# A change to a kernel

A Trainium2 kernel in Tile for eight cores. Each change is traced through the code before it is run; then its result is given, and at the end why.

## The inputs

From the reference program:

~~~python
kernel_name = 'mk_conv_preact_d1_conv_nhwc16_r2_6c1e6b'
_drawn_inputs = setup_float32
def setup_float32(seed: int=0):
    np.random.seed(seed)
    _w = jnp.asarray
    def _rec_inputs():
        import jax
        import jax.numpy as jnp
        _gk = jax.random.key(0)
        x = -0.0002928 + 1 * jax.random.normal(jax.random.fold_in(_gk, 1), (8, 256, 32, 16), jnp.float32)
        return x
    x = _rec_inputs()
    def _L0_conv_setup():
        import jax, jax.numpy as jnp
        import numpy as np
        B, S, C_IN, M = (8, 256, 32, 16)
        C_OUT, N_HEADS = (32, 8)
        C_H = C_OUT * N_HEADS
        def _mv_linear(x, W, b):
            return jnp.einsum('oc,bscm->bsom', W, x) + b[None, None, :, None]
        key = jax.random.key(0)
        ks = jax.random.split(key, 9)
        scale = 0.02
        return {'x': jax.random.normal(ks[0], (B, S, C_IN, M), dtype=jnp.float32), 'Wq': jax.random.normal(ks[1], (C_H, C_IN), dtype=jnp.float32) * scale, 'bq': jnp.zeros((C_H,), dtype=jnp.float32), 'Wk': jax.random.normal(ks[2], (C_H, C_IN), dtype=jnp.float32) * scale, 'bk': jnp.zeros((C_H,), dtype=jnp.float32), 'Wv': jax.random.normal(ks[3], (C_H, C_IN), dtype=jnp.float32) * scale, 'bv': jnp.zeros((C_H,), dtype=jnp.float32), 'Wo': jax.random.normal(ks[4], (C_OUT, C_H), dtype=jnp.float32) * scale, 'bo': jnp.zeros((C_OUT,), dtype=jnp.float32)}
    _L0_conv_all = _L0_conv_setup()
    _L0_conv_in = {k: v for k, v in _L0_conv_all.items() if k in ('Wq', 'bq', 'Wk', 'bk', 'Wv', 'bv', 'Wo', 'bo')}
    del _L0_conv_all
    return {'x': x, 'L0_conv_Wq': _L0_conv_in['Wq'], 'L0_conv_bq': _L0_conv_in['bq'], 'L0_conv_Wk': _L0_conv_in['Wk'], 'L0_conv_bk': _L0_conv_in['bk'], 'L0_conv_Wv': _L0_conv_in['Wv'], 'L0_conv_bv': _L0_conv_in['bv'], 'L0_conv_Wo': _L0_conv_in['Wo'], 'L0_conv_bo': _L0_conv_in['bo']}
def setup_float32(seed=0):
    import zlib
    import numpy as np
    out = dict(_drawn_inputs(seed))
    spreads = {'L0_conv_bq': (0.0, 0.388),
     'L0_conv_bk': (0.0, 0.338),
     'L0_conv_bv': (0.0, 0.1),
     'L0_conv_bo': (0.0, 0.1)}
    factors = {'L0_conv_Wq': 8.0, 'L0_conv_Wk': 3.111}
    for name, (base, spread) in spreads.items():
        noise = np.random.default_rng([zlib.crc32(name.encode()), seed]).standard_normal(out[name].shape)
        drawn = base * np.exp(spread * noise) if base else spread * noise
        out[name] = jnp.asarray(drawn.astype(out[name].dtype))
    for name, factor in factors.items():
        out[name] = (out[name] * factor).astype(out[name].dtype)
    return out
def setup_inputs():
    return {k: jnp.asarray(v).astype(jnp.bfloat16) for k, v in setup_float32(0).items()}
~~~

## The kernel

This version passes the check below.

~~~python
from contextlib import ExitStack
import concourse.bass as bass
import concourse.tile as tile
from concourse import mybir
from concourse.libnrt import PhysicalAddress
from concourse.masks import make_identity
from concourse.replica_groups import get_dma_mask_from_physical, logical_to_physical_core_id
BF = mybir.dt.bfloat16
F32 = mybir.dt.float32
I32 = mybir.dt.int32
ALU = mybir.AluOpType
ACT = mybir.ActivationFunctionType
AX = mybir.AxisListType
ENG = mybir.EngineType
EPS = 1e-5
ORDER = """
sum0 sq0 dupk sum1 sq1 dupq st0s st1s msq0 sq2 wqt cen0 v0 wkt sq3 sum23 gra0 av0 wqT1 msq1 cen1 wkT
v1 stat23 sq6 gmm0 av1 wqT0 va23 gra1 tmm0 vb23.D sq7 vc23.D gmm1 wot tev0.A vd23.P sum47 tmm1 pow23
sq4 qk0a sq5 wotc.D qk0b max0a tev1.A qk1 n2.P max0b stat47 exp0a qk2 n3.D va47 exp0b max1 vb47.P
gram2 qk3 vc47.P gm2 vd47.P exp1 max2 pow47 tm2 xt0 max3 te2.A xe0.D n6.P exp2 qk4 n4.D r0.D qk5
n5.D n7.P max4 exp3 gram4 qk6 gm4 max5 cs0 exp4 gram6 r1.P tm4 max6 qk7 exp5 gm6 dupv te4.D cs1 xt2
exp6 csc0 max7 qk8 wos0.P tm6 xe2.D r2.P exp7 max8 wf0 qk9 wb0 qk10 te6.A open r3.D max9 cs2 exp8
fin0 cs3 max10 xt4 exp9 csc1 qk11 y0 wos1.P xe4.D qk12 max11 send0 exp10 wf1 r4.D wb1 cs4 max12
exp11 fin1 qk13 y1 rcvx0 qk14 wos2.D exp12 ilx0.P r5.D max13 wf2 cs5 qk15 wos3.D exp13 wb2 max14
fin2 rcvy0 wf3 stx0 xt6 send1 wb3 ily0.A y2 send2 rcvx1 r6.D max15 rcvy1 cs6 ilx1.P exp14 fin3 sty0
ily1.D wos4.D sty1 exp15 y3 wf4 ra7 xe6.D rcvx2 csa7 stx1 send3 wb4 il2.A fin4 rb7 wos5.D y4 csb7
wf5 rcvx3 wos6.D send4 wb5 st2 wf6 il3.D fin5 wb6 y5 send5 st3 fin6 il4.A y6 send6 ila5.D ilb5.A st4
ila6.D ilb6.A sta6 stb6
"""
def input_shard_spec():
    return {"x": (None, None, None, ("core_a", "core_b", "hbm"))}
class CopyOnAct:
    def __init__(self, nc):
        self.tensor_copy = nc.scalar.copy
def kernel(tc, ins, outs):
    nc = tc.nc
    x, out = ins["x"], outs[0]
    Wq, Wk, Wv, Wo = (ins["L0_conv_W" + k] for k in "qkvo")
    bq, bk, bv, bo = (ins["L0_conv_b" + k] for k in "qkvo")
    NB = 8
    groups = [(0, 2, (0, 1)), (2, 4, (0, 1)), (4, 5, (0, 1)), (5, 6, (0, 1)), (6, 7, (0, 1)), (7, 8, (0,)), (7, 8, (1,))]
    lo_of, hi_of, ms_of = zip(*groups)
    group_of = {(b, m): gi for gi, (lo, hi, ms) in enumerate(groups) for b in range(lo, hi) for m in ms}
    width = [(hi - lo) * len(ms) for lo, hi, ms in groups]
    with (
        tc.sbuf_pool(name="const", bufs=1) as cp,
        tc.sbuf_pool(name="work", bufs=2) as wp,
        tc.psum_pool(name="pqk", bufs=4) as pqk,
        tc.psum_pool(name="pg", bufs=1) as ppg,
        tc.psum_pool(name="pt", bufs=1) as ppt,
        tc.psum_pool(name="pc", bufs=2) as ppc,
        tc.manual_schedule(engines={ENG.PE, ENG.Activation, ENG.DVE, ENG.Pool, ENG.SP}),
        ExitStack() as stack,
    ):
        x_sb = cp.tile([128, NB, 2, 64], BF, name="x_sb")
        xv = x.rearrange("b (p s) c m -> p b (s c m)", p=128)
        x_dst = x_sb[:].rearrange("p b s f -> p b (s f)")
        wq_in = cp.tile([128, 2, 32], BF, name="wq_in")
        wk_in = cp.tile([128, 2, 32], BF, name="wk_in")
        wv_in = cp.tile([128, 2, 32], BF, name="wv_in")
        wo_in = cp.tile([32, 256], BF, name="wo_in")
        bv_in = cp.tile([128, 2], BF, name="bv_in")
        bo_own = cp.tile([66, 2, 32], BF, name="bo_own")
        warm = cp.tile([1, 2], F32, name="warm")
        wview = lambda w: w.rearrange("(h p) c -> p h c", h=2)
        rows = lambda v, n: v[None, :].to_broadcast([n, 256])
        nc.vector.memset(warm[:], 0.0)
        wkT = cp.tile([66, 256], BF, name="wkT")
        wqT = cp.tile([66, 2, 256], BF, name="wqT")
        blank = cp.tile([128, 512 * max(width)], BF, name="blank")
        nc.vector.memset(wqT[64:66], 0.0)
        nc.vector.memset(bo_own[:], 0.0)
        nc.scalar.activation(out=warm[:, 1:2], in_=warm[:, 0:1], func=ACT.Exp)
        nc.sync.dma_start(out=x_dst[:, 0:2], in_=xv[:, 0:2])
        nc.sync.dma_start(out=wk_in[:], in_=wview(Wk))
        nc.sync.dma_start(out=wq_in[:], in_=wview(Wq))
        nc.sync.dma_start(out=x_dst[:, 2:4], in_=xv[:, 2:4])
        nc.sync.dma_start(out=wkT[64:66], in_=rows(bk, 2))
        nc.sync.dma_start(out=x_dst[:, 4:8], in_=xv[:, 4:8])
        for m in range(2):
            nc.sync.dma_start(out=wqT[64 + m : 65 + m, m], in_=rows(bq, 1))
        nc.sync.dma_start(out=wv_in[:], in_=wview(Wv))
        nc.sync.dma_start(out=wo_in[:], in_=Wo[:, :])
        nc.sync.dma_start(out=bv_in[:], in_=bv.rearrange("(h p) -> p h", h=2))
        for m in range(2):
            nc.sync.dma_start(out=bo_own[64 + m : 65 + m, m], in_=bo[None, :])
        par = cp.tile([66, 66], I32, name="par")
        nc.gpsimd.iota(par[:], pattern=[[1, 66]], base=0, channel_multiplier=1)
        ident = cp.tile([128, 128], BF, name="ident")
        make_identity(nc, ident[:])
        nc.gpsimd.memset(blank[:].bitcast(F32), 0.0)
        avg = cp.tile([128, 128], F32, name="avg")
        nc.vector.memset(avg[:], 1.0 / 16384.0)
        xc = cp.tile([128, NB, 2, 66], BF, name="xc")
        nc.vector.memset(xc[:, :, :, 64:66], 1.0)
        par2 = cp.tile([66, 66], I32, name="par2")
        nc.vector.tensor_scalar(par2[:], par[:], 1, None, op0=ALU.bitwise_and)
        mask = cp.tile([66, 66], F32, name="mask")
        nc.vector.tensor_scalar(mask[:], par2[:], -1.0, 1.0, op0=ALU.mult, op1=ALU.add)
        mone = cp.tile([128, 4], F32, name="mone")
        nc.vector.memset(mone[:], -1.0)
        mhalf = cp.tile([128, NB], F32, name="mhalf")
        nc.vector.memset(mhalf[:], -0.5)
        avs = [cp.tile([66, 1], F32, name=f"av{b}") for b in range(2)]
        for t in avs:
            nc.vector.memset(t[64:66], 1.0)
        y_all = [cp.tile([128, 8, 64 * w], BF, name=f"y_all{gi}") for gi, w in enumerate(width)]
        for t, w in zip(y_all, width):
            nc.sync.dma_start(out=t[:].rearrange("p r f -> p (r f)"), in_=blank[:, 0 : 512 * w])
        junk = cp.tile([128, NB, 128], BF, name="junk")
        st = cp.tile([128, 2, NB], F32, name="st")
        rstd = cp.tile([128, NB], F32, name="rstd")
        v0s = [cp.tile([128, 1], F32, name=f"v0_{b}") for b in range(2)]
        def squares(b):
            nc.scalar.activation(
                out=junk[:, b], in_=x_sb[:, b].rearrange("p s f -> p (s f)"), func=ACT.Square,
                accum_out=st[:, 1, b : b + 1],
            )
        def row_sums(lo, hi):
            nc.vector.tensor_reduce(
                out=st[:, 0, lo:hi], in_=x_sb[:, lo:hi].rearrange("p b s f -> p b (s f)"), axis=AX.X, op=ALU.add
            )
        def stats_pe(lo, hi):
            ps = ppc.tile([128, 2, hi - lo], F32, name="pc")
            nc.tensor.matmul(ps[:], avg[:], st[:, :, lo:hi], start=True, stop=True)
            return ps
        def dup(w_in, w2):
            for h in range(2):
                nc.gpsimd.tensor_copy(
                    out=w2[:, h, 0:64].rearrange("p (c m) -> p c m", m=2),
                    in_=w_in[:, h].unsqueeze(2).to_broadcast([128, 32, 2]),
                )
        def dup_v():
            for m in range(2):
                nc.gpsimd.tensor_copy(out=wv2[:, :, m, m:64:2], in_=wv_in[:])
                nc.gpsimd.tensor_copy(out=wv2[:, :, m, 64 + m], in_=bv_in[:])
        wk2 = cp.tile([128, 2, 64], BF, name="wk2")
        wq2 = cp.tile([128, 2, 64], BF, name="wq2")
        def weight_T(w2):
            ps = pqk.tile([64, 256], BF, name="qk")
            for h in range(2):
                nc.tensor.transpose(ps[:, h * 128 : (h + 1) * 128], w2[:, h, :], ident[:])
            return ps[:]
        wv2 = cp.tile([128, 2, 2, 66], BF, name="wv2")
        nc.gpsimd.memset(wv2[:], 0.0)
        woT = cp.tile([128, 2, 32], BF, name="woT")
        t_sbs, xcTs, pgs, gms, pts, ptxs, stash = {}, {}, {}, {}, {}, {}, {}
        def centre(b, M):
            nc.vector.tensor_scalar(xc[:, b, :, 0:64], x_sb[:, b], M, None, op0=ALU.subtract)
        def normalize(b, eng):
            eng.tensor_scalar(
                xc[:, b, :, 0:64], x_sb[:, b], ms[:, 0, b : b + 1], rstd[:, b : b + 1],
                op0=ALU.subtract, op1=ALU.mult,
            )
        def gram1(pg, i, b):
            for s in range(2):
                a = xc[:, b, s, :]
                nc.tensor.matmul(pg[:, i], a, a, start=(s == 0), stop=(s == 1))
        def gram(b0):
            pg = ppg.tile([66, 2, 66], F32, name="pg")
            for i in range(2):
                gram1(pg, i, b0 + i)
            pgs[b0] = pg
        def gm_stage(b0):
            gm = wp.tile([66, 2, 66], BF, name="gm")
            nc.vector.tensor_tensor(
                out=gm[:], in0=pgs[b0][:], in1=mask[:].unsqueeze(1).to_broadcast([66, 2, 66]), op=ALU.mult
            )
            gms[b0] = gm
        def tm_stage(b0):
            pts[b0] = ppt.tile([66, 2, 256], F32, name="pt")
            for i in range(2):
                nc.tensor.matmul(pts[b0][:, i], gms[b0][:, i], wkT[:], start=True, stop=True)
        def t_evac(b0, eng):
            pt = pts[b0]
            t_sb = wp.tile([66, 2, 256], BF, name="t_sb", bufs=3)
            eng.tensor_copy(out=t_sb[:], in_=pt[:])
            for i in range(2):
                t_sbs[b0 + i] = t_sb[:, i]
        def xcT_pe(b0):
            ptx = ppg.tile([66, 2, 2, 128], BF, name="pg")
            for i in range(2):
                for s in range(2):
                    nc.tensor.transpose(ptx[:, i, s], xc[:, b0 + i, s, :], ident[:])
            ptxs[b0] = ptx
        def xcT_evac(b0, eng):
            xcT = wp.tile([66, 2, 2, 128], BF, name="xcT", bufs=4)
            if b0 == 0:
                for i in range(2):
                    if eng is nc.vector:
                        eng.tensor_scalar(xcT[:, i], ptxs[0][:, i], avs[i][:], None, op0=ALU.mult)
                    else:
                        nc.scalar.activation(out=xcT[:, i], in_=ptxs[0][:, i], func=ACT.Copy, scale=avs[i][:])
            else:
                eng.tensor_copy(out=xcT[:], in_=ptxs[b0][:])
            for i in range(2):
                xcTs[b0 + i] = xcT[:, i]
        def wo_transpose():
            stash["wot"] = ps = ppc.tile([128, 2, 32], BF, name="pc")
            wo_v = wo_in[:].rearrange("o (h p) -> o h p", h=2)
            for h in range(2):
                nc.tensor.transpose(ps[:, h], wo_v[:, h], ident[0:32, 0:32])
        ms = cp.tile([128, 2, NB], F32, name="ms")
        sq = cp.tile([128, NB], F32, name="sq")
        vv = cp.tile([128, NB], F32, name="vv")
        def var_a(ps, lo, hi):
            nc.vector.tensor_copy(out=ms[:, :, lo:hi], in_=ps[:])
        def var_b(lo, hi, eng):
            eng.tensor_tensor(out=sq[:, lo:hi], in0=ms[:, 0, lo:hi], in1=ms[:, 0, lo:hi], op=ALU.mult)
        def var_c(lo, hi, eng):
            eng.tensor_tensor(out=vv[:, lo:hi], in0=ms[:, 1, lo:hi], in1=sq[:, lo:hi], op=ALU.subtract)
        def var_d(lo, hi, eng):
            eng.tensor_scalar(vv[:, lo:hi], vv[:, lo:hi], 0.0, EPS, op0=ALU.max, op1=ALU.add)
        def rstd_of(lo, hi):
            nc.gpsimd.tensor_tensor(out=rstd[:, lo:hi], in0=vv[:, lo:hi], in1=mhalf[:, lo:hi], op=ALU.pow)
        qks, nms, es, rss = {}, {}, {}, {}
        def qk_stage(u):
            b, m = divmod(u, 2)
            qk = pqk.tile([128, 2, 256], F32, name="qk")
            dst = [qk[:, h] for h in range(2)]
            qks[u] = [(qk, 2), dst]
            for h in range(2):
                nc.tensor.matmul(
                    dst[h], wqT[:, m, h * 128 : (h + 1) * 128], t_sbs[b], start=True, stop=True
                )
        def max_half(u, i):
            qk, w = qks[u][i]
            nm = wp.tile([128, w], F32, name=f"nm{w}", bufs=4)
            nc.vector.tensor_reduce(out=nm[:], in_=qk[:], axis=AX.X, op=ALU.max, negate=True)
            nms.setdefault(u, []).extend(nm[:, i : i + 1] for i in range(w))
        def max_stage(u):
            max_half(u, 0)
        def exp_half(u, h):
            b, m = divmod(u, 2)
            j = 2 * m + h
            if j == 0:
                es[b] = wp.tile([128, 4, 256], BF, name="e", bufs=3)
                rss[b] = wp.tile([128, 4], F32, name="rs", bufs=3)
            nc.scalar.activation(
                out=es[b][:, j], in_=qks[u][-1][h], func=ACT.Exp, bias=nms[u][h],
                accum_out=rss[b][:, j : j + 1],
            )
        def exp_stage(u):
            for h in range(2):
                exp_half(u, h)
        pcs, woss, wbs, rs, cs_sbs = {}, {}, {}, {}, {}
        def r_stage(b, ms=(0, 1), eng=nc.vector):
            n = 2 * len(ms)
            rt = wp.tile([128, n], BF, name=f"r{n}")
            with nc.allow_low_precision("softmax weights feed a bf16 matmul"):
                if eng is nc.vector:
                    eng.reciprocal(out=rt[:], in_=rss[b][:, 2 * ms[0] : 2 * ms[0] + n])
                else:
                    eng.tensor_tensor(out=rt[:], in0=rss[b][:], in1=mone[:], op=ALU.pow)
            for m in ms:
                rs[b, m] = rt[:, 2 * (m - ms[0]) : 2 * (m - ms[0]) + 2]
        def colsum_stage(b, ms=(0, 1)):
            gi = group_of[b, ms[0]]
            if gi not in pcs:
                if ms == (1,):
                    pcs[gi] = pqk.tile([128, 512], F32, name="qk")
                else:
                    pcs[gi] = ppc.tile([128, 512], F32, name="pc")
            cs = pcs[gi][:, 0 : 2 * width[gi]].rearrange("p (b m k) -> p b m k", m=len(ms), k=2)
            for i, m in enumerate(ms):
                for k in range(2):
                    for h in range(2):
                        nc.tensor.matmul(
                            cs[:, b - lo_of[gi], i, k : k + 1], es[b][:, 2 * m + h, k * 128 : (k + 1) * 128],
                            rs[b, m][:, h : h + 1], start=(h == 0), stop=(h == 1),
                        )
        def cs_copy(gi):
            cs_sbs[gi] = wp.tile([128, 2 * width[gi]], F32, name="cs_sb")
            nc.vector.tensor_copy(out=cs_sbs[gi][:], in_=pcs[gi][:, 0 : 2 * width[gi]])
        def wos_stage(gi):
            w = width[gi]
            wos = wp.tile([128, w, 2, 32], BF, name=f"wos{w}")
            eng, cs = nc.vector, pcs[gi][:, 0 : 2 * w]
            if gi in cs_sbs:
                eng, cs = nc.gpsimd, cs_sbs[gi][:]
            eng.tensor_tensor(
                out=wos[:],
                in0=woT[:].unsqueeze(1).to_broadcast([128, w, 2, 32]),
                in1=cs.rearrange("p (a k) -> p a k", k=2).unsqueeze(3).to_broadcast([128, w, 2, 32]),
                op=ALU.mult,
            )
            woss[gi] = wos
        def wf_of(gi):
            return pcs[gi][0:66, 16 : 16 + 32 * width[gi]]
        def wf_stage(gi):
            lo, hi, ms = groups[gi]
            wf = wf_of(gi).rearrange("p (b m o) -> p b m o", b=hi - lo, m=len(ms))
            wos = woss[gi][:].rearrange("p (b m) k o -> p b m k o", m=len(ms))
            for i, m in enumerate(ms):
                for k in range(2):
                    nc.tensor.matmul(wf[:, :, i], wv2[:, k, m, :], wos[:, :, i, k], start=(k == 0), stop=(k == 1))
        def wb_stage(gi):
            lo, hi, ms = groups[gi]
            n, k = hi - lo, len(ms)
            wb = wp.tile([66, n, 32, k], BF, name=f"wb{n * k}")
            wf = wf_of(gi).rearrange("p (b m o) -> p b m o", b=n, m=k)
            wbv = wb[:].rearrange("p b o m -> p b m o")
            bias = bo_own[:, ms[0] : ms[0] + k]
            nc.vector.tensor_tensor(
                out=wbv, in0=wf, in1=bias.unsqueeze(1).to_broadcast([66, n, k, 32]), op=ALU.add
            )
            wbs[gi] = wb
        def fin_of(gi):
            n = hi_of[gi] - lo_of[gi]
            return pcs[gi][:, 144 : 144 + 64 * width[gi]].rearrange("p (b s f) -> p b s f", b=n, s=2)
        def fin_stage(gi):
            fin, wb = fin_of(gi), wbs[gi]
            for i in range(hi_of[gi] - lo_of[gi]):
                for s in range(2):
                    nc.tensor.matmul(
                        fin[:, i, s], xcTs[lo_of[gi] + i][:, s], wb[:, i].rearrange("p o m -> p (o m)"),
                        start=True, stop=True,
                    )
        def y_stage(gi):
            lo, hi, ms = groups[gi]
            n = hi - lo
            xs = x_sb[:, lo:hi]
            if len(ms) == 1:
                xs = xs.rearrange("p b s (c m) -> p b s c m", m=2)[:, :, :, :, ms[0]]
            nc.vector.tensor_tensor(
                out=y_all[gi][:, 0].rearrange("p (b s f) -> p b s f", b=n, s=2), in0=fin_of(gi), in1=xs, op=ALU.add
            )
        def open_exchange():
            nonlocal cc
            cc = stack.enter_context(
                tc.collective(
                    replica_groups=[list(range(8))], shared_outs=[t[:] for t in y_all], sems=len(groups) + n_pairs + 1,
                )
            )
        n_pairs = sum(w == 4 for w in width)
        def pieces(gi):
            if width[gi] < 4:
                return [(gi, 0, 64 * width[gi])]
            return [(gi, 0, 128), (len(groups) + gi, 128, 256)]
        def receive(arm, dst, sem, acquire):
            others = [
                logical_to_physical_core_id(arm.logical + k, arm.node_id_4, trn_type="TRN2") for k in range(1, 8)
            ]
            inc = sum(get_dma_mask_from_physical(p, dst).bit_count() for p in others)
            cc.wait_inc(sem, inc, acquire=[acquire])
        def receive_piece(gi, i):
            for arm in tc.SwitchCoreId([ENG.Pool], n=512):
                if arm.logical % 8 == 0:
                    dst = logical_to_physical_core_id(arm.logical, arm.node_id_4, trn_type="TRN2")
                    sem, f0, f1 = pieces(gi)[i]
                    receive(arm, dst, cc.sems[sem], y_all[gi][:, :, f0:f1])
        def send(gi):
            for arm in tc.SwitchCoreId([ENG.Pool], n=512):
                r = arm.logical % 8
                dst = logical_to_physical_core_id(arm.logical - r, arm.node_id_4, trn_type="TRN2")
                if r == 0:
                    if gi == 0:
                        cc.wait_entry_barrier(synchronizes=[t[:] for t in y_all])
                    if gi >= len(groups) - 3:
                        receive(arm, dst, cc.sems[gi], y_all[gi][:])
                else:
                    to = PhysicalAddress.from_phys(dst)
                    mask_to_dst = get_dma_mask_from_physical(arm.pa.phys, dst)
                    for sem, f0, f1 in pieces(gi):
                        cc.remote_dma(
                            y_all[gi][:, r, f0:f1], y_all[gi][:, 0, f0:f1], remote_sem=cc.sems[sem], pid=to.pnc,
                            routing_id=to.rid, dma_engine_mask=mask_to_dst, local_sem=cc.sems[-1],
                        )
                    if gi == len(groups) - 1:
                        cc.wait_inc(
                            cc.sems[-1], (len(groups) + n_pairs) * mask_to_dst.bit_count(),
                            acquire_for_writing=[t[:] for t in y_all], block_collective=True,
                        )
        cc = None
        yos = {}
        parts = {"": (0, 2), "x": (0, 2), "y": (2, 4), "a": (0, 1), "b": (1, 2)}
        def interleave(gi, eng, part):
            lo, hi, ms = groups[gi]
            q0, q1 = parts[part]
            n = 2 * (hi - lo)
            if ms != (1,):
                yos[gi, part] = cp.tile([128, q1 - q0, 32, 8, 2], BF, name=f"yo{gi}{part}")
            yo = yos[group_of[lo, 0], part]
            if len(ms) == 1:
                src = y_all[gi][:].rearrange("p r (q c) -> p q c r", q=n)
                dst = yo[:, :, :, :, ms[0]]
            else:
                src = y_all[gi][:].bitcast(F32).rearrange("p r (q c) -> p q c r", q=n)
                dst = yo[:].rearrange("p q c r m -> p q (c r m)").bitcast(F32).rearrange(
                    "p q (c r) -> p q c r", r=8
                )
            def copy():
                for q in range(q0, q1):
                    eng.tensor_copy(out=dst[:, q - q0], in_=src[:, q])
            if gi >= 2 and eng is not nc.gpsimd:
                copy()
                return
            engine = {id(nc.gpsimd): ENG.Pool, id(nc.vector): ENG.DVE}.get(id(eng), ENG.Activation)
            for arm in tc.SwitchCoreId([engine], n=512):
                if arm.logical % 8 == 0:
                    copy()
        def store(gi, part):
            yo = yos[group_of[lo_of[gi], 0], part]
            q0, q1 = parts[part]
            b = lo_of[gi] + q0 // 2
            for arm in tc.SwitchCoreId([ENG.SP], n=512):
                if arm.logical % 8 == 0:
                    if q1 - q0 == 2:
                        nc.sync.dma_start(
                            out=out[b].rearrange("(p s) c m -> p (s c m)", p=128),
                            in_=yo[:].rearrange("p s c r m -> p (s c r m)"),
                        )
                    else:
                        nc.sync.dma_start(
                            out=out[b].rearrange("(p s) c m -> s p (c m)", s=2)[q0],
                            in_=yo[:].rearrange("p s c r m -> p (s c r m)"),
                        )
        def msq_stage(b):
            stash["msq", b] = msq = cp.tile([128, 1], F32, name=f"msq{b}")
            mean = stash["st", b][:, 0, 0:1]
            nc.vector.tensor_scalar(msq[:], mean, mean, EPS, op0=ALU.mult, op1=ALU.subtract)
        def v_stage(b):
            nc.vector.tensor_scalar(
                v0s[b][:], stash["st", b][:, 1, 0:1], stash["msq", b][:], EPS, op0=ALU.subtract, op1=ALU.max
            )
        def av_stage(b):
            nc.gpsimd.tensor_tensor(
                out=avs[b][0:64], in0=v0s[b][0:64], in1=mhalf[0:64, 0:1], op=ALU.pow
            )
        def gram_first(b):
            stash["pg", b] = pg = ppg.tile([66, 1, 66], F32, name="pg")
            gram1(pg, 0, b)
        def gm_first(b):
            stash["gm", b] = gm = cp.tile([66, 66], BF, name=f"gm0_{b}")
            nc.vector.scalar_tensor_tensor(
                out=gm[:], in0=stash["pg", b][:, 0], scalar=avs[b][:], in1=mask[:], op0=ALU.mult, op1=ALU.mult
            )
        def tm_first(b):
            stash["pt", b] = pt = (ppc if b else ppt).tile([66, 256], F32, name="pc" if b else "pt")
            nc.tensor.matmul(pt[:], stash["gm", b][:], wkT[:], start=True, stop=True)
        def t_first(b, e):
            t0 = cp.tile([66, 256], BF, name=f"t0_{b}")
            if e == "A":
                nc.scalar.activation(out=t0[:], in_=stash["pt", b][:], func=ACT.Copy, scale=avs[b][:])
            else:
                nc.vector.tensor_scalar(t0[:], stash["pt", b][:], avs[b][:], None, op0=ALU.mult)
            t_sbs[b] = t0[:]
        def wq_evac(m):
            nc.scalar.activation(out=wqT[0:64, m], in_=stash["wqt"], func=ACT.Copy, scale=mask[0:64, m : m + 1])
        def qk_half(h):
            half = pqk.tile([128, 1, 256], F32, name="qk")
            qks.setdefault(0, [[]])[-1].append(half[:, 0])
            qks[0].insert(-1, (half, 1))
            nc.tensor.matmul(
                half[:, 0], wqT[:, 0, h * 128 : (h + 1) * 128], t_sbs[0], start=True, stop=True
            )
        copiers = {"A": CopyOnAct(nc), "P": nc.gpsimd, "D": nc.vector}
        on_engine = {}
        todo = dict(
            sum23=lambda: row_sums(2, 4), sum47=lambda: row_sums(4, 8), pow23=lambda: rstd_of(2, 4),
            dupk=lambda: dup(wk_in, wk2), dupq=lambda: dup(wq_in, wq2),
            wkt=lambda: stash.update(wkt=weight_T(wk2)), wqt=lambda: stash.update(wqt=weight_T(wq2)),
            wkT=lambda: nc.scalar.copy(out=wkT[0:64], in_=stash["wkt"]),
            qk0a=lambda: qk_half(0), qk0b=lambda: qk_half(1),
            exp0a=lambda: exp_half(0, 0), exp0b=lambda: exp_half(0, 1),
        )
        for b in range(2):
            todo[f"sum{b}"] = lambda b=b: row_sums(b, b + 1)
            todo[f"st{b}s"] = lambda b=b: stash.update({("st", b): stats_pe(b, b + 1)})
        for lo, hi in ((2, 4), (4, 8)):
            q = f"{lo}{hi - 1}"
            todo["stat" + q] = lambda lo=lo, hi=hi: stash.update({("ms", lo): stats_pe(lo, hi)})
            todo["va" + q] = lambda lo=lo, hi=hi: var_a(stash["ms", lo], lo, hi)
            for name, f in zip("bcd", (var_b, var_c, var_d)):
                on_engine[f"v{name}{q}"] = lambda e, f=f, lo=lo, hi=hi: f(lo, hi, copiers[e])
        for m, letter in enumerate("ab"):
            todo[f"r{letter}7"] = lambda m=m: r_stage(7, (m,))
            todo[f"cs{letter}7"] = lambda m=m: colsum_stage(7, (m,))
        todo["max0a"] = lambda: max_half(0, 0)
        todo["max0b"] = lambda: max_half(0, 1)
        todo["dupv"] = dup_v
        todo["wot"] = wo_transpose
        on_engine["wotc"] = lambda e: copiers[e].tensor_copy(out=woT[:], in_=stash["wot"][:])
        todo["open"] = open_exchange
        todo["pow47"] = lambda: rstd_of(4, 8)
        by_number = dict(
            max=max_stage, exp=exp_stage, qk=qk_stage, gram=gram, gm=gm_stage, tm=tm_stage, xt=xcT_pe,
            cs=colsum_stage, csc=cs_copy, wf=wf_stage, wb=wb_stage, fin=fin_stage,
            y=y_stage, send=send, rcvx=lambda gi: receive_piece(gi, 0), rcvy=lambda gi: receive_piece(gi, 1), sq=squares, msq=msq_stage, v=v_stage, av=av_stage, gra=gram_first,
            gmm=gm_first, tmm=tm_first, wqT=wq_evac, cen=lambda b: centre(b, stash["st", b][:, 0, 0:1]),
        )
        on_engine.update(
            tev=t_first,
            te=lambda b, e: t_evac(b, copiers[e]),
            r=lambda b, e: r_stage(b, eng=copiers[e]),
            wos=lambda gi, e: wos_stage(gi),
            n=lambda b, e: normalize(b, nc.gpsimd if e == "P" else nc.vector),
            xe=lambda b, e: xcT_evac(b, CopyOnAct(nc) if e == "A" else nc.vector),
        )
        for part in parts:
            on_engine["il" + part] = lambda gi, e, part=part: interleave(gi, copiers[e], part)
            by_number["st" + part] = lambda gi, part=part: store(gi, part)
        for word in ORDER.split():
            name, _, e = word.partition(".")
            stage = name.rstrip("0123456789")
            if name in todo:
                todo[name]()
            elif name in on_engine:
                on_engine[name](e)
            elif e:
                on_engine[stage](int(name[len(stage) :]), e)
            else:
                by_number[stage](int(name[len(stage) :]))
~~~

## The check

Each version is built for the chip and then run in the instruction-level simulator with its race detector on. The run must end, and the outputs must be finite and agree with the reference within bounds. A version can fail by a data race, a semaphore race, a deadlock, NaN or inf, wrong values, a read of memory that it has not written, or a refusal by the build. The simulator fills memory that was never written with NaN and refuses most reads of bytes that still belong to an earlier tile. Tile gives a tile its slot at its first write; tiles of one tag take their slots in the order in which the code first writes them, while other ready work may be reordered; a deadlock over slots is found when the kernel is built.

## Change 1, to the kernel above

~~~diff
--- before.py
+++ after.py
@@ -14,18 +14,18 @@
 ENG = mybir.EngineType
 EPS = 1e-5
 ORDER = """
-sum0 sq0 dupk sum1 sq1 dupq st0s st1s msq0 sq2 wqt cen0 v0 wkt sq3 sum23 gra0 av0 wqT1 msq1 cen1 wkT
-v1 stat23 sq6 gmm0 av1 wqT0 va23 gra1 tmm0 vb23.D sq7 vc23.D gmm1 wot tev0.A vd23.P sum47 tmm1 pow23
-sq4 qk0a sq5 wotc.D qk0b max0a tev1.A qk1 n2.P max0b stat47 exp0a qk2 n3.D va47 exp0b max1 vb47.P
-gram2 qk3 vc47.P gm2 vd47.P exp1 max2 pow47 tm2 xt0 max3 te2.A xe0.D n6.P exp2 qk4 n4.D r0.D qk5
-n5.D n7.P max4 exp3 gram4 qk6 gm4 max5 cs0 exp4 gram6 r1.P tm4 max6 qk7 exp5 gm6 dupv te4.D cs1 xt2
-exp6 csc0 max7 qk8 wos0.P tm6 xe2.D r2.P exp7 max8 wf0 qk9 wb0 qk10 te6.A open r3.D max9 cs2 exp8
-fin0 cs3 max10 xt4 exp9 csc1 qk11 y0 wos1.P xe4.D qk12 max11 send0 exp10 wf1 r4.D wb1 cs4 max12
-exp11 fin1 qk13 y1 rcvx0 qk14 wos2.D exp12 ilx0.P r5.D max13 wf2 cs5 qk15 wos3.D exp13 wb2 max14
-fin2 rcvy0 wf3 stx0 xt6 send1 wb3 ily0.A y2 send2 rcvx1 r6.D max15 rcvy1 cs6 ilx1.P exp14 fin3 sty0
-ily1.D wos4.D sty1 exp15 y3 wf4 ra7 xe6.D rcvx2 csa7 stx1 send3 wb4 il2.A fin4 rb7 wos5.D y4 csb7
-wf5 rcvx3 wos6.D send4 wb5 st2 wf6 il3.D fin5 wb6 y5 send5 st3 fin6 il4.A y6 send6 ila5.D ilb5.A st4
-ila6.D ilb6.A sta6 stb6
+sq0 sum0 dupk sum1 sq1 dupq st0s st1s msq0 sq3 wqt cen0 v0 sq2 sum23 gra0 wkt av0 wqT0 msq1 cen1
+wqT1 v1 stat23 gmm0 wkT av1 va23 sq7 gra1 tmm0 vb23.D sq6 vc23.D gmm1 wot tev0.A vd23.P sum47 tmm1
+pow23 sq5 qk0a sq4 wotc.D qk0b max0a tev1.A qk1 n2.P max0b stat47 exp0a qk2 n3.D va47 exp0b max1
+vb47.P gram2 qk3 vc47.P gm2 vd47.P exp1 max2 pow47 tm2 xt0 max3 te2.A xe0.D n6.P exp2 qk4 n4.D n5.D
+qk5 n7.P max4 exp3 gram4 qk6 r0.D gm4 max5 cs0 exp4 tm4 r1.P max6 qk7 exp5 te4.D dupv cs1 gram6 csc0
+exp6 max7 qk8 wos0.P qk9 r2.D gm6 open exp7 max8 wf0 cs2 tm6 wb0 max9 exp8 fin0 qk10 r3.D y0 send0
+cs3 te6.A max10 qk11 exp9 csc1 qk12 max11 wos1.P xt2 max12 exp10 wf1 rcvx0 qk13 xe2.D ilx0.P r4.D
+exp11 wb1 cs4 max13 fin1 qk14 csc2 exp12 y1 xt4 rcvy0 r5.D stx0 wos2.P max14 cs5 ily0.P exp13 wf2
+xe4.D qk15 wos3.D xt6 wb2 max15 exp14 wf3 fin2 send1 sty0 wb3 rcvx1 y2 fin3 send2 r6.D exp15 ilx1.D
+rcvy1 cs6 ra7 y3 send3 stx1 ily1.D xe6.A csa7 wos4.D sty1 wos5.D rcvx2 rb7 wf4 wf5 csb7 il2.D rcvx3
+wb4 il3.A wos6.D st2 wb5 fin4 wf6 fin5 y4 send4 y5 send5 st3 wb6 fin6 il4.D ila5.A y6 send6 ilb5.D
+st4 ila6.A ilb6.D sta6 stb6
 """
 def input_shard_spec():
     return {"x": (None, None, None, ("core_a", "core_b", "hbm"))}
~~~

### Trace

**Step 1. The diff.** There is one hunk, and it rewrites `ORDER`; no function changes.
- The opening is permuted: squares run 0, 1, 3, 2, 7, 6, 5, 4, `wqT0` comes before `wqT1`, and `wkt` and `wkT` move. This touches `st`, `wqT`, `wkT` and tag "qk".
- The middle moves `r0.D`, `n5.D`, `gram6`, `gm6`, `tm6`, `te6.A`, `xt2`, `xe2.D`, `xt4`, `open` and the `cs`/`wf`/`fin` words. This touches tags "pg", "pt", "pc", "qk", "e", "rs" and "r4".
- `r2` goes from Pool to DVE. `csc2` is new, so `wos2` runs on Pool from tag "cs_sb". `xe6` goes from DVE to ACT.
- The tail changes engines: `ily0.P`, `ilx1.D`, `il2.D`, `il3.A`, `il4.D`, `ila5.A`, `ilb5.D`, `ila6.A`, `ilb6.D`. This touches the `yo` tiles and `y_all`.

**Step 2. Is any word lost or doubled?** Counting the new text gives qk0a, qk0b and 1–15; the same for max and exp; `sq0`–`sq7`; `n2`–`n7`; `r0`–`r6`, `ra7`, `rb7`; `cs0`–`cs6`, `csa7`, `csb7`; wos, wf, wb, fin, y and send 0–6. There are six receives (`rcvx0`–`rcvx3`, `rcvy0`, `rcvy1`) and nine stores. Only `csc2` is added, and nothing is missing.

**Step 3. Do the opening reads follow their writes?**
- `st0s` and `st1s` follow `sum0 sq0 sum1 sq1`.
- `stat23` needs `sq2`, `sq3` and `sum23`, and all three precede it.
- `stat47` needs `sq4`–`sq7` and `sum47`; the last of them, `sq4`, precedes `wotc.D`, well before `stat47`.
- `tmm0` reads `wkT`, whose copy stands just after `gmm0`.
- `gmm0` follows `av0`, and `gmm1` follows `av1`.
- `qk0a` reads `wqT[:, 0]` and `qk1` reads `wqT[:, 1]`; both evacuations are earlier.

No early read precedes its writer.

**Step 4. Tag "qk", four slots.** First writes run wqt, wkt, qk0a, qk0b, qk1, … qk15, csb7.
- qk1 takes wqt's slot, after both `wqT0` and `wqT1`. qk2 takes wkt's, after `wkT`. qk3 needs exp0a and qk4 needs exp0b; both stand earlier.
- From qk5 on, qk(u) needs exp(u−4). qk8 follows exp4, and qk9 follows exp5. qk10 follows exp6, qk11 follows exp7, and qk12 follows exp8. qk13, qk14 and qk15 follow exp9, exp10 and exp11.
- csb7 takes qk12's slot, and exp12 is far ahead of it.

Tag "nm2" also has four slots. max12 needs exp8, max13 needs exp9 and max15 needs exp11; each is earlier. Each max follows its qk and each exp its max, including `qk12 max11`, where qk11 is already issued.

**Step 5. Tag "pg", one slot.** The sequence is gra0, gra1, gram2, xt0, gram4, gram6, xt2, xt4, xt6.
- gra1 follows `gmm0`, gram2 follows `gmm1`, and xt0 follows `gm2`.
- gram4 follows `xe0.D`, gram6 follows `gm4`, and xt2 follows `gm6`.
- xt4 follows `xe2.D`, and xt6 follows `xe4.D` (`xe4.D qk15 wos3.D xt6`).

Tag "pt": tm2 follows `tev0.A`, tm4 follows `te2.A`, and tm6 follows `te4.D`. qk12, which reads `t_sbs[6]`, follows `te6.A`. All releases lie backward in the list.

**Step 6. Tag "pc", two slots.** The order is st0s, st1s, stat23, wot, tmm1, stat47, groups 0, 1, 2, 3, 4, 5.
- stat23 follows `v0`, wot follows `v1`, tmm1 follows `va23`, and stat47 follows `wotc.D`.
- `cs0` follows `tev1.A`, and `cs2` follows `va47`.
- `cs4` needs group 0 finished: `y0` precedes it.
- `cs5` needs group 1: `fin1 qk14 csc2 exp12 y1 … cs5`, so it is released.
- `cs6` needs `y2`: `y2 fin3 send2 r6.D exp15 ilx1.D rcvy1 cs6`.
- `csa7` needs `y3`: `ra7 y3 … csa7`.

No "pc" cycle exists.

**Step 7. Softmax buffers.** "e" and "rs" have three slots.
- exp6 needs `cs0`, exp8 needs `cs1`, and exp10 needs `cs2`, which stands in `wf0 cs2 tm6`. exp12 needs `cs3`, and exp14 needs `cs4`. All precede.
- "r4" has two slots: `r2.D` needs `cs0`, `r4.D` needs `cs2`, `r5.D` needs `cs3`, and `r6.D` needs `cs4`. Each is met.
- Could an r read unfinished sums? `r0.D` follows exp1, `r1.P` exp3, `r2.D` exp5, `r3.D` exp7, `r4.D` exp9, `r5.D` exp11, `r6.D` exp13, and `ra7` exp15.

`r2.D` takes the `reciprocal` branch, inside `allow_low_precision`, as `r0.D` does. The bf16 output is therefore permitted.

**Step 8. The new `csc2`.** `cs_copy(2)` makes `[128, 2 * width[2]]` = [128, 4] F32 in tag "cs_sb". Slots go csc0, csc1, csc2, so csc2 waits for `wos0.P`, which is well earlier.

It reads `pcs[2][:, 0:4]`, written by `cs4`, which stands just before. `wos_stage(2)` then finds `gi in cs_sbs` and runs on Pool. Would Pool touch PSUM? No: `cs_sbs[gi][:]` is SBUF, and `woT` is SBUF too. The Trainium skill's PSUM page bars GpSimd from PSUM, and this branch obeys. `wf2` follows `wos2.P`.

**Step 9. Groups sharing a bank.** cs, wf and fin share one "pc" bank, and a start flag clears written-bits over the bank. Could a start fall inside another's open pair? Each start/stop pair is issued adjacently on PE within its loop, and finished columns keep their data. `cs2` between `wf0` and `fin0` targets another tile. No partial sum is lost.

**Step 10. `xe6.A`.** The lambda passes `CopyOnAct(nc)`. Since b0 = 6, the line is `eng.tensor_copy(out=xcT[:], in_=ptxs[b0][:])`, which becomes `nc.scalar.copy`. ScalarE may read any dtype in PSUM, and the output is SBUF. The "xcT" tag has four slots for four tiles. `fin4` follows.

**Step 11. The finishing chain.** `fin0` needs `xe0.D` and `wb0`; `fin1` needs `xe2.D` and `wb1`; `fin2` needs `xe4.D` and `wb2`; `fin3` needs `wb3`. All precede. Tag "wb2" gives `wb4` the slot freed by `fin2`, and "wos2" gives `wos4` the slot freed by `wf2`. `dupv` precedes `wf0`. `wf5` follows `wos5.D`, and `wf6` follows `wos6.D`.

**Step 12. The exchange.** `open` precedes `y0`, and `send0` follows `y0` and `open`. The `blank` fills of `y_all` are far earlier. Each send follows its y.

On rank 0, `rcvx0`, `rcvy0`, `rcvx1`, `rcvy1`, `rcvx2` and `rcvx3` each follow the send word of the same group. Other ranks wait for nothing from rank 0 in the printed code apart from the collective's own entry. Each piece has its own semaphore, and the final count uses `cc.sems[-1]`, unchanged. No wait can take another piece's increment.

**Step 13. Interleave engines.** `ily0.P` and `ilx1.D` take the `SwitchCoreId` path with `ENG.Pool` and `ENG.DVE`, and the map names both. Each follows its receive: `rcvy0 … ily0.P`, `rcvx1 … ilx1.D`, `rcvy1 … ily1.D`. Does DVE read `y_all` that Pool acquired? The `acquire=[acquire]` argument gives Tile the dependence, over exactly `f0:f1`; x covers 0:128 and q 0–1 at 64 columns each, and y the rest.

`il2.D` follows `rcvx2`, `il3.A` follows `rcvx3`, `il4.D` follows `send4`, and `ila5.A` follows `send5`. Both `ila6.A` and `ilb6.D` follow `send6`. Part a's two writers are both ACT and part b's both DVE, in separate `yo` tiles. `sta6` and `stb6` come last, and every other store follows its interleave.

**Step 14. Weighing.** The edges formed by data and by slots all point backward in the list, so the reordering closes no cycle. The riskiest new access is `ilx1.D`, a DVE read of remotely written bytes; the `acquire` in `receive` for `rcvx1` closes it. The next riskiest, `wos2.P`, is closed by `cs_sbs[gi][:]`. What stays open is the collective's internals, which are not printed. The forecast is that the version passes.

Verdict before the run: it passes the check (chance of passing: 93 in 100).

### Result

The version passed the check.

## Why change 1 passed

A near version failed with a data race:

~~~text
concourse.bass_interp.WorkerRaceCondition: Worker process crashed during simulation: 1 (exit code 1)
Worker 1 raised bass_rust.RaceCondition: Multi-core race on y_all2_168: prior op issued by core 3, current op issued by core 0 (detected on core 0)
READ(y_all2_168) without proper synchronization with prior op WRITE(y_all2_168) that updates collective_2_88 to 16, but this READ only waited on collective_2_88 >= 0.
[cut]
~~~

From that version to this one:

~~~diff
--- before.py
+++ after.py
@@ -15,16 +15,16 @@
 EPS = 1e-5
 ORDER = """
-sq0 sum0 dupk sum1 sq1 dupq st0s st1s msq0 sq2 wkt cen0 v0 wqt sq3 sum23 gra0 av0 wkT msq1 wqT1 cen1
-v1 stat23 wqT0 gmm0 av1 va23 sq7 gra1 tmm0 vb23.D sq6 vc23.D gmm1 wot tev0.A vd23.P sum47 tmm1 pow23
-sq4 qk0a sq5 wotc.D qk0b max0a tev1.A qk1 n3.P max0b stat47 exp0a qk2 n2.D va47 exp0b max1 vb47.P
-gram2 qk3 vc47.P gm2 vd47.P exp1 max2 pow47 tm2 xt0 max3 te2.A n5.P exp2 n4.D qk4 xe0.D qk5 r0.D
-dupv max4 exp3 gram4 qk6 n7.P gm4 max5 cs0 exp4 tm4 n6.P max6 qk7 exp5 r1.D te4.D cs1 gram6 csc0
-exp6 max7 qk8 wos0.P qk9 gm6 open r2.D exp7 max8 wf0 cs2 xt2 wb0 max9 exp8 fin0 qk10 r3.D y0 send0
-tm6 exp9 xe2.D cs3 max10 qk11 xt4 te6.A csc1 r4.D max11 wos1.P cs4 exp10 qk12 csc2 rcvx0 xe4.D wf1
-ilx0.P max12 qk13 exp11 qk14 wb1 max13 fin1 exp12 qk15 rcvy0 y1 stx0 wos2.P r5.D ily0.P max14 exp13
-cs5 wf2 xt6 wos3.D wb2 max15 exp14 fin2 wf3 send1 sty0 wb3 rcvx1 y2 fin3 r6.D exp15 ilx1.D cs6 rcvy1
-send2 ra7 y3 stx1 send3 ily1.D xe6.A csa7 wos4.D sty1 wos5.D rb7 wf4 wf5 csb7 il2.A wb4 wos6.D fin4
-wb5 fin5 y4 send4 rcvx2 il3.A wf6 st2 y5 send5 wb6 fin6 st3 y6 send6 rcvx3 il4.D ila5.A ilb5.D st4
-ila6.A ilb6.D sta6 stb6
+sq0 sum0 dupk sum1 sq1 dupq st0s st1s msq0 sq3 wqt cen0 v0 sq2 sum23 gra0 wkt av0 wqT0 msq1 cen1
+wqT1 v1 stat23 gmm0 wkT av1 va23 sq7 gra1 tmm0 vb23.D sq6 vc23.D gmm1 wot tev0.A vd23.P sum47 tmm1
+pow23 sq5 qk0a sq4 wotc.D qk0b max0a tev1.A qk1 n2.P max0b stat47 exp0a qk2 n3.D va47 exp0b max1
+vb47.P gram2 qk3 vc47.P gm2 vd47.P exp1 max2 pow47 tm2 xt0 max3 te2.A xe0.D n6.P exp2 qk4 n4.D n5.D
+qk5 n7.P max4 exp3 gram4 qk6 r0.D gm4 max5 cs0 exp4 tm4 r1.P max6 qk7 exp5 te4.D dupv cs1 gram6 csc0
+exp6 max7 qk8 wos0.P qk9 r2.D gm6 open exp7 max8 wf0 cs2 tm6 wb0 max9 exp8 fin0 qk10 r3.D y0 send0
+cs3 te6.A max10 qk11 exp9 csc1 qk12 max11 wos1.P xt2 max12 exp10 wf1 rcvx0 qk13 xe2.D ilx0.P r4.D
+exp11 wb1 cs4 max13 fin1 qk14 csc2 exp12 y1 xt4 rcvy0 r5.D stx0 wos2.P max14 cs5 ily0.P exp13 wf2
+xe4.D qk15 wos3.D xt6 wb2 max15 exp14 wf3 fin2 send1 sty0 wb3 rcvx1 y2 fin3 send2 r6.D exp15 ilx1.D
+rcvy1 cs6 ra7 y3 send3 stx1 ily1.D xe6.A csa7 wos4.D sty1 wos5.D rcvx2 rb7 wf4 wf5 csb7 il2.D rcvx3
+wb4 il3.A wos6.D st2 wb5 fin4 wf6 fin5 y4 send4 y5 send5 st3 wb6 fin6 il4.D ila5.A y6 send6 ilb5.D
+st4 ila6.A ilb6.D sta6 stb6
 """
 def input_shard_spec():
~~~

The easiest break is a rank 0 read of `y_all` placed before its receive. By the settled rule, `cc.wait_inc`, as `receive` calls it, only declares a count; an access to a buffer in `acquire=` waits for it only if it comes later. So position in `ORDER` decides. Groups 2 and 3 get no receive from `send`, because `if gi >= len(groups) - 3:` starts at group 4. They rely on `rcvx2` and `rcvx3` alone.

The near version has `il2.A wb4 wos6.D fin4` ahead of `rcvx2`, and `il3.A` ahead of `rcvx3`. Its message names exactly this: core 0's READ of `y_all2_168` "only waited on collective_2_88 >= 0", while core 3's WRITE updates that semaphore to 16. The message does not name the instruction, but `il2.A` holds the only read of group 2's `y_all` that the printed code gives core 0; `il3.A` has the same fault, not reached in that run.

This version prints `rcvx2 rb7 wf4 wf5 csb7 il2.D rcvx3 wb4 il3.A`, so each receive comes first. The copies of groups 2 and 3 stand outside any arm (`if gi >= 2 and eng is not nc.gpsimd`), so by the settled join rule they wait for the largest count over the arms.

The slot orders for "qk", "pg", "pt" and "pc" also close backward.

The trace in hindsight. The forecast was right. Step 13 decided it with "`il2.D` follows `rcvx2`, `il3.A` follows `rcvx3`", the two orders that the near version breaks, and with `il4.D` after `send4`, whose `receive` covers group 4. Step 12 supports it by placing all six receives.

Step 14 named `ilx1.D` as riskiest; the near version shows groups 2 and 3 to be the more fragile place, though the same `acquire` rule closes both. Step 14 left the collective's internals open, since they are not printed; the pass settles them for the simulator's check, and a run on a chip was not run.

To carry over. When a reordering moves receives and the copies that read remotely written buffers, check for each group that its `wait_inc` is announced before the first reader, and note which groups get their receive inside `send` and which only from a separate word.
